# A change to a kernel

A Trainium2 kernel in raw Bass. Each change is traced through the code before it is run; then its result is given, and at the end why.

## The inputs

From the reference program:

~~~python
kernel_name = 'mk_vit_tower_d1_tok_img256_r4_409429'
~~~

The reference program's inputs, by name, type and shape:

~~~text
x: float32 [32, 64, 64, 3]
L0_tok_input_grid: float32 [64, 64, 2]
L0_tok_P_w: float32 [5, 32]
L0_tok_P_b: float32 [32]
L0_tok_spec_wr: float32 [4, 32, 32, 16, 16]
L0_tok_spec_wi: float32 [4, 32, 32, 16, 16]
L0_tok_conv_w: float32 [4, 32, 32, 3, 3]
L0_tok_conv_b: float32 [4, 32]
L0_tok_Q1_w: float32 [32, 32]
L0_tok_Q1_b: float32 [32]
L0_tok_Q2_w: float32 [32, 1]
L0_tok_Q2_b: float32 [1]
L0_attn_W: float32 [64, 64]
L0_ffn_hl_w: float32 [4, 16, 64]
L0_ffn_hl_b: float32 [4, 16]
L0_ffn_wq: float32 [4, 4, 16, 16]
L0_ffn_wk: float32 [4, 16, 16]
L0_ffn_wv: float32 [4, 16, 16]
L0_ffn_gate_w: float32 [4, 4, 64]
L0_ffn_gate_b: float32 [4, 4]
L0_ffn_ln_g: float32 [16]
L0_ffn_ln_b: float32 [16]
L0_ffn_fc1_w: float32 [16, 16]
L0_ffn_fc1_b: float32 [16]
L0_ffn_fc2_w: float32 [16, 16]
L0_ffn_fc2_b: float32 [16]
L0_ffn_fnorm_g: float32 [16]
L0_ffn_fnorm_b: float32 [16]
L0_ffn_fgate_w: float32 [4, 64]
~~~

## The kernel

This version passes the check below. Parts that the changes do not touch are left out, as marked.

~~~python
from contextlib import ExitStack
import numpy as np
import concourse.bass as bass
from concourse import mybir
F32 = mybir.dt.float32
F32R = mybir.dt.float32r
ALU = mybir.AluOpType
ACT = mybir.ActivationFunctionType
AX = mybir.AxisListType
ds = bass.ds
B, H, W = 32, 64, 64
C = 32
NL = 4
MODES = 16
G = 32
PITCH = G + 1
ROW = 2 * PITCH
AREA = PITCH * ROW
PAIRS = B // 2
HALF = G * G // 2
XIN = 20
def dft_constants():
    th = 2 * np.pi / H
    ex = np.zeros((2, 2, G, 2, 2, MODES))
    ey = np.zeros((2, 2, G, 2, 2, MODES, 2))
    iy = np.zeros((4, MODES, 2, 2, 2, 4, 16, 2))
    ix = np.zeros((4, 2, 2, 4, 2, 2, 2, 2, G))
    k, g = np.arange(MODES), np.arange(G)
    for s in range(2):
        a = th * np.outer(2 * g + s, k)
        for r in range(2):
            ex[s, r, :, r, 0] = np.cos(a)
            ex[s, r, :, r, 1] = -np.sin(a)
    for r in range(2):
        a = th * np.outer(2 * g + r, k)
        for b in range(2):
            ey[b, r, :, 0, b, :, 0] = np.cos(a)
            ey[b, r, :, 0, b, :, 1] = -np.sin(a)
            ey[b, r, :, 1, b, :, 0] = np.sin(a)
            ey[b, r, :, 1, b, :, 1] = np.cos(a)
    ih = np.arange(16)
    for q in range(4):
        for il in range(2):
            for r in range(2):
                a = th * np.outer(k, 4 * ih + 2 * il + r)
                iy[q, :, 0, 0, il, q, :, r] = np.cos(a)
                iy[q, :, 1, 0, il, q, :, r] = -np.sin(a)
                iy[q, :, 0, 1, il, q, :, r] = np.sin(a)
                iy[q, :, 1, 1, il, q, :, r] = np.cos(a)
        for kyb in range(4):
            ky = 4 * q + kyb
            w = (1.0 if ky == 0 else 2.0) / (H * W)
            for s in range(2):
                a = th * ky * (2 * g + s)
                for b in range(2):
                    for il in range(2):
                        ix[q, 0, il, kyb, b, s, il, b] = w * np.cos(a)
                        ix[q, 1, il, kyb, b, s, il, b] = -w * np.sin(a)
    parts = [ex.reshape(128, 64), ey.reshape(128, 128), iy.reshape(128, 512), ix.reshape(128, 256)]
    return np.concatenate(parts, axis=1).astype(np.float32)
def build(nc, xin_d, pw_d, pb_d, dft_d, spec_d, conv_d, convb_d, q1w_d, q1b_d, q2w_d, q2b_d, tail_d, onehot_d, causal_d, out_d):
    x_d = nc.dram_tensor("activations", [PAIRS, 128, G * ROW], F32, kind="Internal").ap()
    h_d = nc.dram_tensor("tower_out", [PAIRS, 4, 2 * G * G], F32, kind="Internal").ap()
    build_tower(nc, xin_d, pw_d, pb_d, dft_d, spec_d, conv_d, convb_d, q1w_d, q1b_d, q2w_d, q2b_d, x_d, h_d)
    build_tail(nc, h_d, tail_d, onehot_d, causal_d, out_d)
def build_tower(nc, xin_d, pw_d, pb_d, dft_d, spec_d, conv_d, convb_d, q1w_d, q1b_d, q2w_d, q2b_d, x_d, h_d):
    with ExitStack() as ctx:
        def sb(name, shape, dt=F32):
            return ctx.enter_context(nc.sbuf_tensor(name, shape, dt))
        def sem(name):
            return ctx.enter_context(nc.semaphore(name))
# ... lines 72 to 75 left out
        ix = dft[:, 704:960].rearrange("p (s n) -> p s n", s=2)
        pw = sb("pw", [128, 128])
        pb = sb("pb", [128, 1])
        q1w = sb("q1w", [128, 128])
        q1b = sb("q1b", [128, 1])
        q2w = sb("q2w", [128, 4])
        q2b = sb("q2b", [128, 1])
        conv_bias = sb("conv_bias", [128, NL])
        bias_now = sb("bias_now", [128, 1])
        conv_stage = sb("conv_stage", [128, 4, 128])
        conv_hi = sb("conv_hi", [128, 4, 128], F32R)
        conv_lo = sb("conv_lo", [128, 4, 128], F32R)
        shared = sb("shared", [128, 4 * B * C])
        xin = shared[:].rearrange("p (k m n) -> p k m n", k=2, m=2)
        x_now = sb("x_now", [128, 2, 2 * G, PITCH])
        halo = sb("halo", [128, AREA])
        halo_hi = sb("halo_hi", [128, 2, AREA], F32R)
        halo_lo = sb("halo_lo", [128, 2, AREA], F32R)
        xt = sb("xt", [128, 2 * G, C])
        ft = sb("ft", [128, 2 * MODES, C])
        spec = sb("spec", [128, 4, 2 * MODES, 4, B])
        wspec = sb("wspec", [128, 4 * MODES, 3, C])
        zt = shared[:].rearrange("p (k b o) -> p k b o", k=4, b=B)
        vt = sb("vt", [128, 2, 16, 2, C])
        biased = sb("biased", [128, 2, HALF])
        hbiased = ft[:].rearrange("p a c -> p (a c)").rearrange("p (u n) -> p u n", u=2)
        hid = xt[:].rearrange("p i c -> p (i c)").rearrange("p (u n) -> p u n", u=4)
        h_now = sb("h_now", [128, 2, HALF])
        psum = ctx.enter_context(nc.psum_tensor("psum", [128, 8, HALF], F32))
        acc = [psum[:, 0, :], psum[:, 1, :]]
        vp = psum[:, 2:4, :].rearrange("p a b -> p (a b)")
        fxp = psum[:, 4:6, :]
        ap_ = psum[:, 6, 0:256]
        yp = psum[:, 7, :]
        zp = psum[:, :, :].rearrange("p a b -> p (a b)")
        s_const = sem("s_const")
        s_const2 = sem("s_const2")
        s_zero = sem("s_zero")
        s_past = sem("s_past")
        s_zhalo = sem("s_zhalo")
        s_zxin = sem("s_zxin")
        s_zspec = sem("s_zspec")
        s_xin = [sem("s_xin0"), sem("s_xin1")]
        s_acc = sem("s_acc")
        s_bias = sem("s_bias")
        s_x = sem("s_x")
        s_store = [sem("s_store0"), sem("s_store1")]
        s_raw = sem("s_raw")
        s_hi = sem("s_hi")
        s_lo = sem("s_lo")
        s_xt = sem("s_xt")
        s_fx = sem("s_fx")
        s_ft = sem("s_ft")
        s_fy = sem("s_fy")
        s_spec = sem("s_spec")
        s_w = sem("s_w")
        s_neg = sem("s_neg")
        s_cw = sem("s_cw")
        s_cwhi = sem("s_cwhi")
# ... lines 135 to 146 left out
        parts = [slice(0, AREA // 2), slice(AREA // 2, AREA)]
        def reached(eng, which, n):
            if not (isinstance(n, int) and n <= 0):
                eng.wait_ge(which, n)
        def over_pairs(eng, pair, after=None):
            pair(0, 0, True)
            pair(1, 1, False)
            with eng.Fori(1, PAIRS // 2) as it:
                pair(it * 2, 0, False)
                pair(it * 2 + 1, 1, False)
        def over_layers(eng, layer):
            with eng.Fori(0, NL - 1) as l:
                layer(l, False)
            layer(NL - 1, True)
        @block.sync
        def _(sp):
            for dst, src in ((pw[:], pw_d), (pb[:], pb_d), (dft[:], dft_d)):
                sp.dma_start(dst, src).then_inc(s_const, 16)
            sp.wait_ge(s_zxin, 1)
            def load_pair(p, k):
                for m in range(2):
                    sp.dma_start(xin[0:XIN, k, m:m + 1, :],
                                 xin_d[:, ds(p * 2 + m, 1), :]).then_inc(s_xin[k], 16)
            load_pair(0, 0)
            load_pair(1, 1)
            for dst, src in ((q1w[:], q1w_d), (q1b[:], q1b_d), (q2w[:], q2w_d), (q2b[:], q2b_d),
                             (conv_bias[:], convb_d)):
                sp.dma_start(dst, src).then_inc(s_const2, 16)
            sp.dma_start(wspec[:, :, 1:3, :], spec_d[0]).then_inc(s_w, 16)
            sp.dma_start(conv_stage[:], conv_d[0]).then_inc(s_cw, 16)
            with sp.Fori(1, PAIRS // 2) as it:
                for k in range(2):
                    sp.wait_ge(s_acc, it * 8 + (4 * k - 4))
                    load_pair(it * 2 + k, k)
            def load_halo(p):
                for s in range(2):
                    for r in range(2):
                        n = G * ROW - (s and r)
                        off = r * ROW + s
                        d = (1 - s) * 64 + (1 - r) * 32
                        g = s * 64 + r * 32
                        sp.dma_start(halo[d:d + 32, off:off + n],
                                     x_d[ds(p, 1), g:g + 32, 0:n].rearrange("a p n -> (a p) n")
                                     ).then_inc(s_raw, 16)
            def layer(l, last):
                for k in range(2):
                    sp.wait_ge(s_store[k], (l + 1) * (16 * PAIRS // 2))
                sp.sem_inc(s_past, 1)
                sp.wait_ge(s_acc, (l + 1) * (4 * PAIRS))
                sp.wait_ge(s_zhalo, 1)
                load_halo(0)
                if not last:
                    sp.wait_ge(s_mix, l + 1)
                    sp.dma_start(wspec[:, :, 1:3, :],
                                 spec_d[ds(l + 1, 1)].rearrange("a p n t o -> (a p) n t o")).then_inc(s_w, 16)
                    sp.wait_ge(s_cwlo, l + 1)
                    sp.wait_ge(s_cwhi, l + 1)
                    sp.dma_start(conv_stage[:],
                                 conv_d[ds(l + 1, 1)].rearrange("a p s n -> (a p) s n")).then_inc(s_cw, 16)
                with sp.Fori(1, PAIRS) as p:
                    sp.wait_ge(s_hi, l * B + p * 2)
                    sp.wait_ge(s_lo, l * B + p * 2)
                    load_halo(p)
            over_layers(sp, layer)
        @block.gpsimd
        def _(pool):
            nc.gpsimd.memset(x_now[:, :, :, G:PITCH], 0.0).then_inc(s_zero, 1)
            nc.gpsimd.memset(spec[:, :, 0:MODES], 0.0).then_inc(s_zspec, 1)
            nc.gpsimd.memset(halo[:], 0.0).then_inc(s_zhalo, 1)
            def store_pair(T, p, k):
                pool.wait_ge(s_x, T * 4 + 4)
                pool.dma_start(x_d[ds(p, 1)].rearrange("a p n -> (a p) n"),
                               x_now[:, k].rearrange("p i j -> p (i j)")).then_inc(s_store[k], 16)
            def negate(l):
                pool.wait_ge(s_w, (l + 1) * 16)
                pool.sem_inc(s_past, 1)
                nc.gpsimd.tensor_scalar(wspec[:, :, 0, :], wspec[:, :, 2, :], -1.0, None,
                                        ALU.mult).then_inc(s_neg, 1)
            negate(0)
            with pool.Fori(0, PAIRS // 2) as it:
                for k in range(2):
                    store_pair(it * 2 + k, it * 2 + k, k)
            with pool.Fori(0, NL - 1) as l:
                negate(l + 1)
                with pool.Fori(0, PAIRS // 2) as it:
                    for k in range(2):
                        store_pair(l * PAIRS + (it * 2 + (k + PAIRS)), it * 2 + k, k)
            with pool.Fori(0, PAIRS // 2) as it:
                for k in range(2):
                    pool.wait_ge(s_h, it * 2 + k + 1)
                    for u in range(4):
                        pool.dma_start(h_d[ds(it * 2 + k, 1), :, HALF * u:HALF * u + HALF]
                                       .rearrange("a p n -> (a p) n"),
                                       h_now[32 * u:32 * u + 4, k, :]).then_inc(s_hst[k], 16)
            for k in range(2):
                pool.wait_ge(s_hst[k], PAIRS // 2 * 4 * 16)
                pool.wait_ge(s_store[k], NL * PAIRS // 2 * 16)
        @block.tensor
        def _(pe):
            mm = nc.tensor.matmul
            def rows_forward(T):
                pe.wait_ge(s_xt, T * 2 + 2)
                reached(pe, s_ft, T)
                for m in range(2):
                    for h in range(2):
                        z = mm(fxp[64 * m:64 * m + 64, h, :], ex, xt[:, 32 * h + m:32 * h + 32:2, :],
                               start=True, stop=True)
                z.then_inc(s_fx, 1)
            def columns_forward(T):
                pe.wait_ge(s_ft, T + 1)
                reached(pe, s_spec, T)
                for kyb in range(4):
                    for ri in range(2):
                        for h in range(2):
                            k0 = ri * MODES + 4 * kyb + 2 * h
                            z = mm(ap_[64 * h:64 * h + 64, 64 * kyb:64 * kyb + 64],
                                   ft[:, k0:k0 + 2, :].rearrange("p a c -> p (a c)"), ey[:, ri, :],
                                   start=(ri == 0), stop=(ri == 1))
                z.then_inc(s_fy, 1)
            def project(T, k, first):
                pe.wait_ge(s_xin[k], (T + (2 - k)) * 16)
                for u in range(4):
                    if not (first and u < 2):
                        pe.wait_ge(s_x, T * 4 + (u - 1))
                    mm(acc[u % 2], pw[:], xin[:, k, :, 256 * u:256 * u + 256].rearrange("p m (i j) -> p i m j", j=G),
                       start=True, stop=True).then_inc(s_acc, 1)
                    if u == 1 and not first:
                        rows_forward(T - 1)
                if not first:
                    columns_forward(T - 1)
            pe.wait_ge(s_const, 16 * 3)
            pe.wait_ge(s_zxin, 1)
            over_pairs(pe, project)
            rows_forward(PAIRS - 1)
            columns_forward(PAIRS - 1)
            pe.wait_ge(s_const2, 16 * 5)
            def mix(l):
                pe.wait_ge(s_spec, (l + 1) * PAIRS)
                pe.wait_ge(s_neg, l + 1)
                pe.wait_ge(s_x, (l + 1) * (4 * PAIRS))
                pe.sem_inc(s_past, 1)
                for kx in range(MODES):
                    for im in range(2):
                        col = (2 * kx + im) * 128
                        for ri in range(2):
                            for kyb in range(4):
                                z = mm(zp[32 * kyb:32 * kyb + 32, col:col + 128],
                                       wspec[:, kyb * MODES + kx, 1 + im - ri, :],
                                       spec[:, kyb, 2 * kx + ri].rearrange("p q b -> p (q b)"),
                                       start=(ri == 0), stop=(ri == 1))
                z.then_inc(s_mix, 1)
            def columns_back(l, p):
                for m in range(4):
                    z = mm(vp[:, 256 * m:256 * m + 256], iy[:, m, :],
                           zt[:, :, ds(p * 2, 2), :].rearrange("p k b o -> p k (b o)"), start=True, stop=True)
                z.then_inc(s_v, 1)
            def conv_units(l, p, k, units):
                T = l * PAIRS + p
                for u in units:
                    pe.wait_ge(s_x, T * 4 + (4 * PAIRS + u - 1))
                    if u == 0:
                        pe.wait_ge(s_hi, T * 2 + 2)
                        pe.wait_ge(s_lo, T * 2 + 2)
                    first = True
                    for wts, img in ((conv_hi, halo_hi), (conv_lo, halo_hi), (conv_hi, halo_lo)):
                        grid = img[:, k].rearrange("p (i j) -> p i j", j=PITCH)
                        for t in range(4):
                            di, dj = t // 2, t % 2
                            mm(acc[u % 2], wts[:, t, :], grid[:, 16 * u + 2 * di:16 * u + 2 * di + 16, dj:dj + G],
                               start=first, stop=False, skip_group_check=True)
                            first = False
                    if u == 0:
                        pe.wait_ge(s_vt, T + 1)
                    for ih in range(4):
                        for s in range(2):
                            z = mm(acc[u % 2][64 * s:64 * s + 64, 128 * ih:128 * ih + 128],
                                   vt[:, k, 4 * u + ih].rearrange("p r o -> p (r o)"), ix[:, s, :],
                                   start=False, stop=True, skip_group_check=True)
                    z.then_inc(s_acc, 1)
            def head_hidden(p, k):
                for u in range(4):
                    pe.wait_ge(s_x, p * 4 + (NL * PAIRS * 4 + u + 1))
                    if u >= 2:
                        pe.wait_ge(s_hid, p * 4 + (u - 1))
                    mm(fxp[:, u % 2, :], q1w[:], x_now[:, k, 16 * u:16 * u + 16, 0:G],
                       start=True, stop=True).then_inc(s_h1, 1)
            def head_out(p):
                pe.wait_ge(s_hid, p * 4 + 4)
                reached(pe, s_h, p)
                for u in range(4):
                    z = mm(yp[32 * u:32 * u + 4, :], q2w[:], hid[:, u, :], start=True, stop=True)
                z.then_inc(s_y, 1)
            def layer(l, last):
# ... lines 340 to 342 left out
                pe.wait_ge(s_cwlo, l + 1)
                def pair(p, k, first):
                    columns_back(l, p)
                    conv_units(l, p, k, (0, 1))
                    if last and not first:
                        head_hidden(p - 1, 1 - k)
                    elif not first:
                        rows_forward(l * PAIRS + p + (PAIRS - 1))
                    conv_units(l, p, k, (2, 3))
                    if last and not first:
                        head_out(p - 1)
                    elif not first:
                        columns_forward(l * PAIRS + p + (PAIRS - 1))
                over_pairs(pe, pair)
                if last:
                    head_hidden(PAIRS - 1, 1)
                    head_out(PAIRS - 1)
                else:
                    rows_forward(l * PAIRS + (2 * PAIRS - 1))
                    columns_forward(l * PAIRS + (2 * PAIRS - 1))
            over_layers(pe, layer)
        @block.scalar
        def _(act):
            copy = nc.scalar.activation
            def spectrum(T, b):
                act.wait_ge(s_fy, T + 1)
                for q in range(4):
                    g = slice(32 * q, 32 * q + 32)
                    z = copy(spec[g, :, :, q, ds(b, 2)],
                             ap_[g, :].rearrange("p (k b f) -> p k f b", k=4, b=2), ACT.Identity)
                z.then_inc(s_spec, 1)
            def project(T, k, first):
                for u in range(4):
                    act.wait_ge(s_acc, T * 4 + u + 1)
                    if u == 0 and not (isinstance(T, int) and T < 2):
                        act.wait_ge(s_store[k], (T - k) * 8)
                        act.wait_ge(s_xt, T * 2 - 2)
                    copy(x_now[:, k, 16 * u:16 * u + 16, 0:G],
                         acc[u % 2].rearrange("p (i j) -> p i j", j=G), ACT.Identity,
                         bias=pb[:]).then_inc(s_x, 1)
                if not first:
                    spectrum(T - 1, T * 2 - 2)
            act.wait_ge(s_const, 16 * 3)
            act.wait_ge(s_zero, 1)
            act.wait_ge(s_zspec, 2)
            over_pairs(act, project)
            spectrum(PAIRS - 1, B - 2)
            act.wait_ge(s_const2, 16 * 5)
            def split_hi(T, k, m):
                act.wait_ge(s_raw, (T + 1) * 64)
                act.wait_ge(s_acc, T * 4 + (4 * PAIRS - 4))
                copy(halo_hi[:, k, parts[m]], halo[:, parts[m]], ACT.Identity).then_inc(s_hi, 1)
            def add_bias(T, u):
                act.wait_ge(s_acc, T * 4 + (4 * PAIRS + u + 1))
                copy(biased[:, u % 2, :], acc[u % 2], ACT.Identity, bias=bias_now[:]).then_inc(s_bias, 1)
            def head_bias(p, u):
                act.wait_ge(s_h1, p * 4 + u + 1)
                copy(hbiased[:, u % 2, :], fxp[:, u % 2, :], ACT.Identity, bias=q1b[:]).then_inc(s_h1b, 1)
            def head_read(p, k, early):
                act.wait_ge(s_y, p + 1)
                if not early:
                    act.wait_ge(s_hst[k], (p - k) * 32)
                for u in range(4):
                    z = copy(h_now[32 * u:32 * u + 4, k, :], yp[32 * u:32 * u + 4, :], ACT.Identity,
                             bias=q2b[32 * u:32 * u + 4, :])
                z.then_inc(s_h, 1)
            def layer(l, last):
                act.wait_ge(s_cw, (l + 1) * 16)
                act.wait_ge(s_acc, (l + 1) * (4 * PAIRS))
                copy(conv_hi[:], conv_stage[:], ACT.Identity).then_inc(s_cwhi, 1)
                act.wait_ge(s_cwlo, l + 1)
                split_hi(l * PAIRS, 0, 0)
                split_hi(l * PAIRS, 0, 1)
                def pair(p, k, first, more=True):
                    T = l * PAIRS + p
                    add_bias(T, 0)
                    add_bias(T, 1)
                    if last and not first:
                        for u in range(4):
                            head_bias(p - 1, u)
                    if more:
                        split_hi(T + 1, 1 - k, 0)
                    add_bias(T, 2)
                    add_bias(T, 3)
                    if more:
                        split_hi(T + 1, 1 - k, 1)
                    if last and not first:
                        head_read(p - 1, 1 - k, isinstance(p, int) and p < 3)
                    elif not first:
                        spectrum(T + (PAIRS - 1), p * 2 - 2)
                pair(0, 0, True)
                pair(1, 1, False)
                with act.Fori(1, PAIRS // 2 - 1) as it:
                    pair(it * 2, 0, False)
                    pair(it * 2 + 1, 1, False)
                pair(PAIRS - 2, 0, False)
                pair(PAIRS - 1, 1, False, more=False)
                if last:
                    for u in range(4):
                        head_bias(PAIRS - 1, u)
                    head_read(PAIRS - 1, 1, False)
                else:
                    spectrum(l * PAIRS + (2 * PAIRS - 1), B - 2)
            over_layers(act, layer)
        @block.vector
        def _(dve):
            vec = nc.vector
            vec.memset(shared[:], 0.0).then_inc(s_zxin, 1)
            vec.memset(spec[:, :, MODES:2 * MODES], 0.0).then_inc(s_zspec, 1)
            def turn_x(T, k, h):
                dve.wait_ge(s_x, T * 4 + 2 * h + 2)
                reached(dve, s_fx, T)
                vec.transpose(xt[:, 32 * h:32 * h + 32, :],
                              x_now[:, k, 32 * h:32 * h + 32, 0:G]).then_inc(s_xt, 1)
            def turn_rows(T):
                dve.wait_ge(s_fx, T + 1)
                reached(dve, s_fy, T)
                vec.transpose(ft[:].rearrange("p k c -> p c k"),
                              fxp.rearrange("p a b -> p (a b)").rearrange("p (i c) -> p c i", c=C)
                              ).then_inc(s_ft, 1)
            def project(T, k, first):
                turn_x(T, k, 0)
                if not first:
                    turn_rows(T - 1)
                turn_x(T, k, 1)
            over_pairs(dve, project)
            turn_rows(PAIRS - 1)
            def split_lo(T, k, m):
                dve.wait_ge(s_hi, T * 2 + m + 1)
                dve.wait_ge(s_acc, T * 4 + (4 * PAIRS - 4))
                vec.tensor_tensor(halo_lo[:, k, parts[m]], halo[:, parts[m]], halo_hi[:, k, parts[m]].bitcast(F32),
                                  ALU.subtract).then_inc(s_lo, 1)
            def leaky(out, src, **kw):
                return vec.scalar_tensor_tensor(out=out, in0=src, scalar=0.01, in1=src, op0=ALU.mult, op1=ALU.max)
            def activate(T, l, last, p, k, u):
                dve.wait_ge(s_bias, T * 4 + u + 1)
                if u == 0:
                    early = isinstance(p, int) and p < 2
                    if not last or early:
                        dve.wait_ge(s_store[k], (T + (PAIRS - k)) * 8)
                    else:
                        dve.wait_ge(s_h1, p * 4 - 4)
                leaky(x_now[:, k, 16 * u:16 * u + 16, 0:G],
                      biased[:, u % 2, :].rearrange("p (i j) -> p i j", j=G)).then_inc(s_x, 1)
            def head_activate(p, u):
                dve.wait_ge(s_h1b, p * 4 + u + 1)
                reached(dve, s_y, p)
                leaky(hid[:, u, :], hbiased[:, u % 2, :]).then_inc(s_hid, 1)
            dve.wait_ge(s_const2, 16 * 5)
            def layer(l, last):
                dve.wait_ge(s_cwhi, l + 1)
                vec.tensor_copy(bias_now[:], conv_bias[:, ds(l, 1)])
                vec.tensor_tensor(conv_lo[:], conv_stage[:], conv_hi[:].bitcast(F32),
                                  ALU.subtract).then_inc(s_cwlo, 1)
                split_lo(l * PAIRS, 0, 0)
                split_lo(l * PAIRS, 0, 1)
                dve.wait_ge(s_mix, l + 1)
                dve.wait_ge(s_acc, (l + 1) * (4 * PAIRS))
                for q in range(4):
                    vec.transpose(zt[:, q], zp.rearrange("p (f q b) -> p q b f", q=4, b=B)[:, q]).then_inc(s_zt, 1)
                def pair(p, k, first, more=True):
                    T = l * PAIRS + p
                    dve.wait_ge(s_v, T + 1)
                    dve.wait_ge(s_acc, T * 4 + (4 * PAIRS - 4))
                    vec.transpose(vt[:, k].rearrange("p h r o -> p (h r) o").rearrange("p y o -> p o y"),
                                  vp.rearrange("p (f o) -> p o f", o=C)).then_inc(s_vt, 1)
                    activate(T, l, last, p, k, 0)
                    activate(T, l, last, p, k, 1)
                    if not last:
                        turn_x(T + PAIRS, k, 0)
                        if not first:
                            turn_rows(T + (PAIRS - 1))
                    elif not first:
                        for u in range(4):
                            head_activate(p - 1, u)
                    if more:
                        split_lo(T + 1, 1 - k, 0)
                    activate(T, l, last, p, k, 2)
                    activate(T, l, last, p, k, 3)
                    if more:
                        split_lo(T + 1, 1 - k, 1)
                    if not last:
                        turn_x(T + PAIRS, k, 1)
                pair(0, 0, True)
                pair(1, 1, False)
                with dve.Fori(1, PAIRS // 2 - 1) as it:
                    pair(it * 2, 0, False)
                    pair(it * 2 + 1, 1, False)
                pair(PAIRS - 2, 0, False)
                pair(PAIRS - 1, 1, False, more=False)
                if last:
                    for u in range(4):
# ... lines 535 to 538 left out
NH, NE, D = 4, 4, 16
TOKENS = B * H // 128 * W
NEG = -1e30
TAIL = [("ident", 128), ("w_attn", 128), ("hl", 128), ("hl_b", 1), ("wq", 256), ("wk", 64), ("wvi", 128),
        ("kmask", 4), ("vmask", 4), ("gate", 32), ("gate_b", 16), ("fc1", 128), ("fc1_b", D), ("fc2", 128),
        ("fc2_b", D), ("ln_g", D), ("ln_b", D), ("fnorm_g", D), ("fnorm_b", D), ("fgate", 8), ("fold", 64)]
def build_tail(nc, h_d, tail_d, onehot_d, causal_d, out_d):
    with ExitStack() as ctx:
        def sb(name, shape, dt=F32):
            return ctx.enter_context(nc.sbuf_tensor(name, shape, dt))
        def sem(name):
            return ctx.enter_context(nc.semaphore(name))
# ... lines 551 to 580 left out
        psum = ctx.enter_context(nc.psum_tensor("t_psum", [128, 8, 512], F32))
        bank = lambda a, n=1: psum[:, a:a + n, :].rearrange("p a b -> p (a b)")
        s_load = sem("t_load")
        s_const = sem("t_const")
        s_zero = sem("t_zero")
# ... lines 586 to 621 left out
        s_stored = sem("t_stored")
        def reached(eng, which, n):
            if n > 0:
                eng.wait_ge(which, n)
        block = ctx.enter_context(nc.Block())
        CHUNK = 8
        @block.sync
        def _(sp):
            for b2 in range(2):
                for s in range(2):
                    for r in range(2):
                        rows = slice(64 * b2 + r, 64 * b2 + 64, 2)
                        sp.dma_start(h_in[rows, :, s, :],
                                     h_d[:, 2 * s + r, :].rearrange("b (i m j) -> i b m j", m=2, j=G)[:, :, b2, :]
                                     ).then_inc(s_load, 16)
            sp.dma_start(consts[:], tail_d).then_inc(s_const, 16)
            sp.dma_start(lq[64:128].rearrange("p b e s -> p b (e s)"), onehot_d).then_inc(s_const, 16)
            sp.dma_start(kr[64:128].rearrange("p b n t -> p b (n t)"), causal_d).then_inc(s_const, 16)
            sp.wait_ge(s_out, 1)
            for b2 in range(2):
                sp.dma_start(out_d[b2:B:2].rearrange("b y x -> y b x"),
                             h1[64 * b2:64 * b2 + 64]).then_inc(s_stored, 16)
            sp.wait_ge(s_stored, 32)
        @block.gpsimd
        def _(pool):
            nc.gpsimd.memset(ebd[:], 0.0).then_inc(s_zero, 1)
        @block.tensor
        def _(pe):
            mm = nc.tensor.matmul
            def turn(src, n, free=None):
                pe.wait_ge(s_norm, n)
                if free:
                    pe.wait_ge(*free)
                for k in range(8):
                    t = nc.tensor.transpose(bank(0, 2)[:, 128 * k:128 * k + 128],
                                            src[:, 2 * k:2 * k + 2, :].rearrange("p a b -> p (a b)"), ident)
                t.then_inc(s_turn, 1)
                pe.wait_ge(s_turned, n)
            pe.wait_ge(s_const, 48)
            turn(z, 1)
            for h in range(2):
# ... lines 663 to 681 left out
            for k in range(4):
                mm(bank(2 + k)[0:64, :], c["hl"][:, 64 * (k // 2):64 * (k // 2) + 64],
                   zT[:, 4 * (k % 2):4 * (k % 2) + 4, :], start=True, stop=True).then_inc(s_mm, 1)
            pe.wait_ge(s_mc, 4)
            toks = lambda k: sxT[:, CHUNK * k:CHUNK * k + CHUNK, :]
            for k in range(4):
                for e in range(NE):
# ... lines 689 to 691 left out
                    mm(bank((6 + e) % 8)[0:64, :], c["wq"][0:64, 64 * e:64 * e + 64], toks(k),
                       start=True, stop=True).then_inc(s_mm, 1)
                mm(bank(2 + k)[0:64, :], c["wk"][0:64, :], toks(k), start=True, stop=True).then_inc(s_mm, 1)
            pe.wait_ge(s_vc, 4)
            for k in range(8):
# ... lines 697 to 760 left out
        def _(act):
            copy = nc.scalar.activation
            def root(n, m):
                act.wait_ge(s_var, n)
                copy(small[:, 3, 0:m], small[:, 2, 0:m], ACT.Sqrt).then_inc(s_std, 1)
            def turned(n):
                act.wait_ge(s_turn, n)
                copy(zT[:].rearrange("p a b -> p (a b)"), bank(0, 2), ACT.Identity).then_inc(s_turned, 1)
            act.wait_ge(s_const, 48)
            root(1, 16)
            turned(1)
            act.wait_ge(s_dif, 1)
            act.wait_ge(s_zero, 1)
            for b2 in range(2):
                g = slice(64 * b2, 64 * b2 + 64)
# ... lines 776 to 778 left out
            act.wait_ge(s_tr, 1)
            copy(ebdT[:].rearrange("p a b -> p (a b)"), bank(0, 4), ACT.Identity).then_inc(s_trc, 1)
            root(2, 16)
            turned(2)
# ... lines 783 to 787 left out
            for k in range(4):
                for e in range(NE):
                    act.wait_ge(s_mm, 4 + 5 * k + e + 1)
                    copy(lq[0:64, CHUNK * k:CHUNK * k + CHUNK, e, :],
                         bank((6 + e) % 8)[0:64, :].rearrange("p (b s) -> p b s", s=H),
                         ACT.Identity).then_inc(s_mc, 1)
            for i in range(B + 4):
                if i < B:
                    act.wait_ge(s_df, i + 1)
                    if i >= 2:
                        act.wait_ge(s_pt, i - 1)
                    copy(prob[:, i % 2, :], dif[:, i % 2, :], ACT.Exp, scale=float(D) ** 0.5).then_inc(s_pr, 1)
                if 1 <= i <= B:
                    j = i - 1
                    act.wait_ge(s_pt, j + 1)
                    if j >= 2:
                        act.wait_ge(s_av, j - 1)
                    copy(probT[:, j % 2, :], bank(2 + j % 2), ACT.Identity).then_inc(s_pc, 1)
                if i >= 4:
                    j = i - 4
                    act.wait_ge(s_qt, j + 1)
                    if j >= 2:
                        act.wait_ge(s_g, j - 1)
                    copy(qT[:, j % 2, :], bank(6)[:, 0:128], ACT.Identity).then_inc(s_qc, 1)
            act.wait_ge(s_gd, 1)
            copy(gs[:], gs[:], ACT.Exp).then_inc(s_ge, 1)
            root(3, 64)
            turned(3)
# ... lines 816 to 822 left out
        def _(dve):
            vec = nc.vector
            chain = [0]
            def link(ins):
                chain[0] += 1
                ins.then_inc(s_dve, 1)
                dve.wait_ge(s_dve, chain[0])
            def wide(a, n):
                return a.unsqueeze(2).to_broadcast([128, a.shape[1], n])
            def normalise(src, out, n, m, eps, count, last=True):
                total, mean, var, root, inv = (small[:, k, 0:m] for k in range(5))
                cen = xc[:].rearrange("p a b -> p (a b)").rearrange("p (m n) -> p m n", n=n)
# ... lines 835 to 847 left out
            def link_free(ins):
                link(ins)
# ... lines 850 to 868 left out
            normalise(h1[:], z[:], W, 16, 1e-5, 2)
            dve.wait_ge(s_const, 48)
            for k in range(4):
                dve.wait_ge(s_mm, 4 + 5 * k + 5)
# ... lines 873 to 887 left out
            for i in range(B + 2):
                if i < B:
# ... lines 890 to 894 left out
                    vec.tensor_tensor(dif[:, i % 2, :].rearrange("p (a t) -> p a t", t=H), s4,
                                      wide(small[:, i % 2, 0:8], H), ALU.subtract).then_inc(s_df, 1)
                if i >= 2:
                    j = i - 2
# ... lines 899 to 922 left out
            link(vec.tensor_reduce(gm, g3, AX.X, ALU.max))
            vec.tensor_tensor(g3, g3, wide(gm, NE), ALU.subtract).then_inc(s_gd, 1)
            dve.wait_ge(s_ge, 1)
            link(vec.tensor_reduce(gm, g3, AX.X, ALU.add))
# ... lines 927 to 969 left out
            link(vec.tensor_reduce(fm, lg, AX.X, ALU.max))
            vec.tensor_tensor(fl, lg, wide(fm, NH), ALU.subtract).then_inc(s_fe, 1)
            dve.wait_ge(s_fee, 1)
            link(vec.tensor_reduce(fm, fl, AX.X, ALU.add))
# ... lines 974 to 977 left out
def tail_inputs(t):
    t = {k: np.asarray(v) for k, v in t.items()}
    def diag(w, n, rows=128):
        a, b = w.shape
        out = np.zeros((rows, n * b), np.float32)
        for k in range(n):
            out[a * k:a * k + a, b * k:b * k + b] = w
        return out
    def heads(ws, rows=128):
        a, b = ws[0].shape
        out = np.zeros((rows, len(ws) * b), np.float32)
        for k, w in enumerate(ws):
            out[a * k:a * k + a, b * k:b * k + b] = w
        return out
# ... lines 992 to 1017 left out
    row = lambda a: np.tile(a.reshape(1, -1), (128, 1))
# ... lines 1019 to 1024 left out
    p["fold"] = np.tile(np.eye(64, dtype=np.float32), (2, 1))
    onehot = np.tile(np.eye(64, dtype=np.float32)[:, None, :], (1, B, NE)).reshape(64, B, NE * H)
    causal = np.where(np.tri(H, dtype=bool), 0.0, NEG).astype(np.float32)
    causal = np.tile(causal[:, None, :], (1, B, NH)).reshape(64, B, NH * H)
    return {"tail": np.concatenate([p[n] for n, _ in TAIL], axis=1), "onehot": onehot, "causal": causal}
def tower_inputs(t):
    x = np.ascontiguousarray(t["x"])
    grid = np.ascontiguousarray(t["L0_tok_input_grid"])
    xin = np.empty((2, 2, 5, B, G, G), np.float32)
    xin[:, :, 0:2] = grid.reshape(G, 2, G, 2, 2).transpose(3, 1, 4, 0, 2)[:, :, :, None]
    xin[:, :, 2:5] = x.reshape(B, G, 2, G, 2, 3).transpose(4, 2, 5, 0, 1, 3)
    def per_pixel(w, rows=128):
        n, m = w.shape
        out = np.zeros((rows, 4 * m), np.float32)
        for g in range(4):
            out[n * g:n * g + n, m * g:m * g + m] = w
        return out
    conv_w = np.asarray(t["L0_tok_conv_w"])
    conv = np.zeros((NL, 2, 2, C, 2, 2, 2, 2, C), np.float32)
    for di in range(2):
        for dj in range(2):
            for r1 in range(2):
                for s1 in range(2):
                    for r in range(2):
                        for s in range(2):
                            ky, kx = 2 * di + r1 - r, 2 * dj + s1 - s
                            if 0 <= ky < 3 and 0 <= kx < 3:
                                conv[:, s1, r1, :, di, dj, s, r, :] = conv_w[:, :, :, ky, kx].transpose(0, 2, 1)
    spec = np.stack([np.asarray(t["L0_tok_spec_wr"]), np.asarray(t["L0_tok_spec_wi"])])
    spec = spec.reshape(2, NL, C, C, MODES, 4, 4).transpose(1, 6, 2, 5, 4, 0, 3)
    four = lambda b: np.tile(np.asarray(b).reshape(-1), 4).reshape(128, 1)
    return {
        "xin": xin.reshape(XIN, B, G * G),
        "pw": per_pixel(np.asarray(t["L0_tok_P_w"])),
        "pb": four(t["L0_tok_P_b"]),
        "dft": dft_constants(),
        "spec": np.ascontiguousarray(spec).reshape(NL, 128, 4 * MODES, 2, C),
        "conv": conv.reshape(NL, 128, 4, 128),
        "convb": np.ascontiguousarray(np.tile(np.asarray(t["L0_tok_conv_b"]), (1, 4)).T),
        "q1w": per_pixel(np.asarray(t["L0_tok_Q1_w"])),
        "q1b": four(t["L0_tok_Q1_b"]),
        "q2w": per_pixel(np.asarray(t["L0_tok_Q2_w"])),
        "q2b": np.tile(np.asarray(t["L0_tok_Q2_b"]).reshape(-1), 128).reshape(128, 1),
    }
def kernel(**inputs):
    import concourse.bacc as bacc
    from concourse.bass_utils import run_bass_kernel_spmd
    nc = bacc.Bacc("TRN2", target_bir_lowering=False, num_devices=1)
    laid = {**tower_inputs(inputs), **tail_inputs(inputs)}
    arrays, args = {}, []
    for name, a in laid.items():
        arrays[f"in_{name}"] = np.ascontiguousarray(a)
        args.append(nc.dram_tensor(f"in_{name}", a.shape, mybir.dt.from_np(a.dtype), kind="ExternalInput").ap())
    args.append(nc.dram_tensor("out", (B, H, W), F32, kind="ExternalOutput").ap())
# ... lines 1079 to 1082 left out
~~~

## The check

Each version is built for the chip and then run in the instruction-level simulator with its race detector on. The run must end, and the outputs must be finite and agree with the reference within bounds. A version can fail by a data race, a semaphore race, a deadlock, NaN or inf, wrong values, a read of memory that it has not written, or a refusal by the build. The simulator fills memory that was never written with NaN and refuses most reads of bytes that still belong to an earlier tile.

## Change 1, to the kernel above

~~~diff
--- before.py
+++ after.py
@@ -91,6 +91,8 @@
         halo = sb("halo", [128, AREA])
         halo_hi = sb("halo_hi", [128, 2, AREA], F32R)
         halo_lo = sb("halo_lo", [128, 2, AREA], F32R)
+        xin_part = [halo_hi[:, k, 0:2 * G * G].rearrange("p (m n) -> p m n", m=2) for k in range(2)]
+        pw_part = sb("pw_part", [128, 128], F32R)
         xt = sb("xt", [128, 2 * G, C])
         ft = sb("ft", [128, 2 * MODES, C])
         spec = sb("spec", [128, 4, 2 * MODES, 4, B])
@@ -116,6 +118,9 @@
         s_zxin = sem("s_zxin")
         s_zspec = sem("s_zspec")
         s_xin = [sem("s_xin0"), sem("s_xin1")]
+        s_pw = sem("s_pw")
+        s_xhi = sem("s_xhi")
+        s_xlo = sem("s_xlo")
         s_acc = sem("s_acc")
         s_bias = sem("s_bias")
         s_x = sem("s_x")
@@ -162,11 +167,10 @@
         def _(sp):
             for dst, src in ((pw[:], pw_d), (pb[:], pb_d), (dft[:], dft_d)):
                 sp.dma_start(dst, src).then_inc(s_const, 16)
-            sp.wait_ge(s_zxin, 1)
+            sp.wait_ge(s_zxin, 2)
             def load_pair(p, k):
-                for m in range(2):
-                    sp.dma_start(xin[0:XIN, k, m:m + 1, :],
-                                 xin_d[:, ds(p * 2 + m, 1), :]).then_inc(s_xin[k], 16)
+                for g in range(4):
+                    sp.dma_start(xin[32 * g:32 * g + XIN, k], xin_d[:, ds(p * 2, 2), :]).then_inc(s_xin[k], 16)
             load_pair(0, 0)
             load_pair(1, 1)
             for dst, src in ((q1w[:], q1w_d), (q1b[:], q1b_d), (q2w[:], q2w_d), (q2b[:], q2b_d),
@@ -176,7 +180,8 @@
             sp.dma_start(conv_stage[:], conv_d[0]).then_inc(s_cw, 16)
             with sp.Fori(1, PAIRS // 2) as it:
                 for k in range(2):
-                    sp.wait_ge(s_acc, it * 8 + (4 * k - 4))
+                    sp.wait_ge(s_xhi, it * 2 + (k - 1))
+                    sp.wait_ge(s_xlo, it * 2 + (k - 1))
                     load_pair(it * 2 + k, k)
             def load_halo(p):
                 for s in range(2):
@@ -210,8 +215,8 @@
             over_layers(sp, layer)
         @block.gpsimd
         def _(pool):
+            nc.gpsimd.memset(xin[:, 0], 0.0).then_inc(s_zxin, 1)
             nc.gpsimd.memset(x_now[:, :, :, G:PITCH], 0.0).then_inc(s_zero, 1)
-            nc.gpsimd.memset(spec[:, :, 0:MODES], 0.0).then_inc(s_zspec, 1)
             nc.gpsimd.memset(halo[:], 0.0).then_inc(s_zhalo, 1)
             def store_pair(T, p, k):
                 pool.wait_ge(s_x, T * 4 + 4)
@@ -222,10 +227,25 @@
                 pool.sem_inc(s_past, 1)
                 nc.gpsimd.tensor_scalar(wspec[:, :, 0, :], wspec[:, :, 2, :], -1.0, None,
                                         ALU.mult).then_inc(s_neg, 1)
+            def input_lo(p, k):
+                pool.wait_ge(s_xhi, p + 1)
+                reached(pool, s_xlo, p)
+                nc.gpsimd.tensor_tensor(xin_part[k][64:128], xin[64:128, k], xin_part[k][64:128].bitcast(F32),
+                                        ALU.subtract).then_inc(s_xlo, 1)
+            pool.wait_ge(s_zhalo, 1)
+            pool.wait_ge(s_zero, 1)
+            input_lo(0, 0)
+            input_lo(1, 1)
+            pool.wait_ge(s_xlo, 2)
+            nc.gpsimd.memset(spec[:, :, 0:MODES], 0.0).then_inc(s_zspec, 1)
+            pool.wait_ge(s_zspec, 1)
+            store_pair(0, 0, 0)
+            with pool.Fori(1, PAIRS // 2) as it:
+                for k in range(2):
+                    input_lo(it * 2 + k, k)
+                    store_pair(it * 2 + (k - 1), it * 2 + (k - 1), 1 - k)
+            store_pair(PAIRS - 1, PAIRS - 1, 1)
             negate(0)
-            with pool.Fori(0, PAIRS // 2) as it:
-                for k in range(2):
-                    store_pair(it * 2 + k, it * 2 + k, k)
             with pool.Fori(0, NL - 1) as l:
                 negate(l + 1)
                 with pool.Fori(0, PAIRS // 2) as it:
@@ -264,18 +284,18 @@
                                    start=(ri == 0), stop=(ri == 1))
                 z.then_inc(s_fy, 1)
             def project(T, k, first):
-                pe.wait_ge(s_xin[k], (T + (2 - k)) * 16)
+                pe.wait_ge(s_xlo, T + 1)
                 for u in range(4):
                     if not (first and u < 2):
                         pe.wait_ge(s_x, T * 4 + (u - 1))
-                    mm(acc[u % 2], pw[:], xin[:, k, :, 256 * u:256 * u + 256].rearrange("p m (i j) -> p i m j", j=G),
+                    mm(acc[u % 2], pw_part[:], xin_part[k][:, :, 256 * u:256 * u + 256].rearrange("p m (i j) -> p i m j", j=G),
                        start=True, stop=True).then_inc(s_acc, 1)
                     if u == 1 and not first:
                         rows_forward(T - 1)
                 if not first:
                     columns_forward(T - 1)
             pe.wait_ge(s_const, 16 * 3)
-            pe.wait_ge(s_zxin, 1)
+            pe.wait_ge(s_pw, 2)
             over_pairs(pe, project)
             rows_forward(PAIRS - 1)
             columns_forward(PAIRS - 1)
@@ -371,7 +391,12 @@
                     z = copy(spec[g, :, :, q, ds(b, 2)],
                              ap_[g, :].rearrange("p (k b f) -> p k f b", k=4, b=2), ACT.Identity)
                 z.then_inc(s_spec, 1)
-            def project(T, k, first):
+            def input_hi(p, k, after):
+                act.wait_ge(s_xin[k], (p + (2 - k)) * 32)
+                if after:
+                    act.wait_ge(s_acc, p * 4 - 4)
+                copy(xin_part[k], xin[:, k], ACT.Identity).then_inc(s_xhi, 1)
+            def project(T, k, first, more=True):
                 for u in range(4):
                     act.wait_ge(s_acc, T * 4 + u + 1)
                     if u == 0 and not (isinstance(T, int) and T < 2):
@@ -380,12 +405,24 @@
                     copy(x_now[:, k, 16 * u:16 * u + 16, 0:G],
                          acc[u % 2].rearrange("p (i j) -> p i j", j=G), ACT.Identity,
                          bias=pb[:]).then_inc(s_x, 1)
+                if more:
+                    input_hi(T + 2, k, True)
                 if not first:
                     spectrum(T - 1, T * 2 - 2)
             act.wait_ge(s_const, 16 * 3)
+            copy(pw_part[:], pw[:], ACT.Identity).then_inc(s_pw, 1)
+            act.wait_ge(s_zxin, 2)
+            input_hi(0, 0, False)
+            input_hi(1, 1, False)
             act.wait_ge(s_zero, 1)
+            project(0, 0, True)
             act.wait_ge(s_zspec, 2)
-            over_pairs(act, project)
+            project(1, 1, False)
+            with act.Fori(1, PAIRS // 2 - 1) as it:
+                project(it * 2, 0, False)
+                project(it * 2 + 1, 1, False)
+            project(PAIRS - 2, 0, False, more=False)
+            project(PAIRS - 1, 1, False, more=False)
             spectrum(PAIRS - 1, B - 2)
             act.wait_ge(s_const2, 16 * 5)
             def split_hi(T, k, m):
@@ -447,8 +484,7 @@
         @block.vector
         def _(dve):
             vec = nc.vector
-            vec.memset(shared[:], 0.0).then_inc(s_zxin, 1)
-            vec.memset(spec[:, :, MODES:2 * MODES], 0.0).then_inc(s_zspec, 1)
+            vec.memset(xin[:, 1], 0.0).then_inc(s_zxin, 1)
             def turn_x(T, k, h):
                 dve.wait_ge(s_x, T * 4 + 2 * h + 2)
                 reached(dve, s_fx, T)
@@ -465,7 +501,18 @@
                 if not first:
                     turn_rows(T - 1)
                 turn_x(T, k, 1)
-            over_pairs(dve, project)
+            dve.wait_ge(s_const, 16 * 3)
+            dve.wait_ge(s_pw, 1)
+            for g in (32, 96):
+                z = vec.tensor_tensor(pw_part[g:g + 32, :], pw[g:g + 32, :], pw_part[g:g + 32, :].bitcast(F32),
+                                      ALU.subtract)
+            z.then_inc(s_pw, 1)
+            project(0, 0, True)
+            vec.memset(spec[:, :, MODES:2 * MODES], 0.0).then_inc(s_zspec, 1)
+            project(1, 1, False)
+            with dve.Fori(1, PAIRS // 2) as it:
+                project(it * 2, 0, False)
+                project(it * 2 + 1, 1, False)
             turn_rows(PAIRS - 1)
             def split_lo(T, k, m):
                 dve.wait_ge(s_hi, T * 2 + m + 1)
@@ -1055,7 +1102,7 @@
     four = lambda b: np.tile(np.asarray(b).reshape(-1), 4).reshape(128, 1)
     return {
         "xin": xin.reshape(XIN, B, G * G),
-        "pw": per_pixel(np.asarray(t["L0_tok_P_w"])),
+        "pw": np.tile(per_pixel(np.asarray(t["L0_tok_P_w"]), 32), (4, 1)),
         "pb": four(t["L0_tok_P_b"]),
         "dft": dft_constants(),
         "spec": np.ascontiguousarray(spec).reshape(NL, 128, 4 * MODES, 2, C),
~~~

### Trace

1. Hunks in order.
   - New view `xin_part[k]` on `halo_hi[:, k, 0:2048]`, and new buffer `pw_part` [128,128] F32R.
   - New semaphores `s_pw`, `s_xhi`, `s_xlo`.
   - SP: waits `s_zxin` 2; `load_pair` issues four DMAs per pair; the reload gate becomes `s_xhi`/`s_xlo`.
   - Pool: memset of `xin[:, 0]`; the spec memset moves later; adds `input_lo`, interleaves the stores, moves `negate(0)` after them.
   - PE: waits `s_xlo` and `s_pw`; matmul operands become F32R.
   - ACT: adds the `pw_part` copy and `input_hi`; the loop is peeled at both ends.
   - DVE: memset of `xin[:, 1]`; subtracts for `pw_part`; the spec memset follows `project(0, 0, True)`.
   - Host: `pw` is tiled four times.

2. Space. Printed tower buffers: constants and small tensors 4912 B (dft taken as 960 columns, its declaration being left out), conv 6144, shared 16384, x_now 16896, halo 8712, halo_hi and halo_lo 34848, xt 8192, ft 4096, spec 65536, wspec 24576, vt 8192, biased 4096, h_now 4096: 206680 B. `pw_part` adds 512, giving 207192 B. The Trainium skill's SBUF page gives about 208 KiB usable, 212992 B, leaving about 5800 B. It fits.

3. Shapes. `shared` has 4096 columns, so `xin[:, k]` is [128,2,1024]. AREA is 33*66 = 2178, so 0:2048 is within one k row and the view is [128,2,1024]. The DMA destination `xin[32 * g:32 * g + XIN, k]` is [20,2,1024], equal to the source. The moving operand is 8*2*32 = 512 columns, one bank. Sound.

4. Arithmetic. `per_pixel(w, 32)` fills 20 of 32 rows, and the tiling gives four copies. ACT rounds all of `pw`; DVE turns quadrants 32 and 96 into remainders. ACT rounds all of `xin`; Pool turns 64:128 into remainders. The groups give hi*hi, lo_w*hi_x, hi_w*lo_x and lo*lo, whose sum is the full product. Rows 20..31 of each group are zero through the two memsets, which both precede the loads by `sp.wait_ge(s_zxin, 2)`. Values look right.

5. Operand rules. The DVE subtracts have both SBUF inputs in the same quadrant. Pool touches SBUF only. PE reads `pw_part` after `pe.wait_ge(s_pw, 2)`: ACT gives the first count, and DVE gives the second only after its own `s_pw` 1 wait. That order is forced, so the partial wait on `s_pw` is unambiguous.

6. Input counts. Each pair adds 4*16 = 64. ACT waits `(p + (2 - k)) * 32`: p=0 gives 64, p=1,k=1 gives 64, p=2,k=0 gives 128, p=15,k=1 gives 512, which is eight loads. Reload at it=1,k=0 waits xhi and xlo 1, so pair 0 is consumed by both readers; it=4,k=1 waits 8, pair 7 consumed; it=7,k=1 waits 14, pair 13 consumed. Correct.

7. Can `input_hi` overwrite an operand in use? For pair p it waits `s_acc` p*4-4; p=2 gives 4, pair 0 finished; p=15 gives 56, pair 13 finished. The matmuls waited for `s_xlo`, so Pool's older write is also ordered. Pool writes pair p only after `s_xhi` p+1, and PE reads after `s_xlo` p+1. No data race here.

8. Later users. `split_hi` for layer 0 follows `act.wait_ge(s_acc, (l + 1) * (4 * PAIRS))` = 64, so all projection reads of `halo_hi` are done. DVE writes `zt` over `shared` only after `s_acc` 64, which implies `s_xlo` 16. Both aliases close.

9. Deadlock? Pool runs lo(0), lo(1), spec memset, store(0), lo(2), store(1), lo(3), store(2). store(0) needs `s_x` 4, from ACT project 0. lo(2) needs `s_xhi` 3, issued at the end of ACT project 0. store(1) needs `s_x` 8, which needs PE project 1 and `s_xlo` 2. ACT project 4 needs store(2), behind lo(3), whose hi comes from ACT project 1. At it=7,k=1 Pool does lo(15) and store(14), then store(15). ACT's loop handles T=2..13 and prepares up to 15; 14 and 15 have `more=False`. `negate(0)` comes after, still before PE's mix needs `s_neg`. ACT project 1 waits `s_zspec` 2, whose DVE half needs only `s_x` 4. No cycle.

10. `s_zspec` now has a partial wait. Pool's memset does `.then_inc(s_zspec, 1)` and then `pool.wait_ge(s_zspec, 1)`. DVE's memset of the other half also does `.then_inc(s_zspec, 1)`, after `project(0, 0, True)`. Is the DVE increment ordered behind Pool's wait? DVE needs `s_x` 4, from ACT, from PE's first four matmuls, from `s_xlo` 1. Pool gives `s_xlo` 1 before its second subtract and its spec memset. So nothing in DVE's chain includes Pool's spec memset or wait.

11. Can DVE come first? Pool, after lo(0), still has a subtract of 2048 columns and a memset of 4*16*128 = 8192 columns. Meanwhile PE, ACT and DVE can finish pair 0; DVE's own memset is also 8192 columns. Either increment may take `s_zspec` from 0 to 1, so Pool's wait can be met by DVE's. ACT's wait for 2 needs both and is unaffected, hence the data stay right. The wait itself is ambiguous: two engines' unordered increments can satisfy it.

12. Do other waits share this? `s_zxin` has two producers, but the printed waits ask for the total 2. `s_zero`, `s_zhalo`, `s_xhi` and `s_xlo` have one producer each. `s_past` is raised on several engines; its waits, if any, are not printed. Only the `s_zspec` wait for 1 stands out.

13. Weighing. Data, values and progress all trace clean. The one fault is `pool.wait_ge(s_zspec, 1)` against DVE's independent increment, unordered on every schedule. A race detector that judges by ordering should report a semaphore race early in the projection phase; the residual doubt is whether it accepts the wait when Pool's own increment comes first. Left-out parts of kernel and layer do not bear on this.

Verdict before the run: it fails with a semaphore race (chance of passing: 27 in 100).

### Result

The version failed with a semaphore race.

~~~text
SemaphoreRace: Pool (I-235) waits for semaphore $106 s_zspec >= 1, which can be met by DVE (I-3015) (incremented it to 1) and also by Pool (I-233) (incremented it to 2): on hardware the wait may pass after either.
~~~

## Trying a fix

Step 10 found this fault: the message names `pool.wait_ge(s_zspec, 1)` (I-235), with Pool's memset (I-233) and DVE's memset (I-3015) as rival increments. Waiting for the total of 2 counts both, and still holds `input_lo(2)`, which starts at partition 64, behind Pool's partition-0 memset.

~~~diff
--- before.py
+++ after.py
@@ -239,5 +239,5 @@
             pool.wait_ge(s_xlo, 2)
             nc.gpsimd.memset(spec[:, :, 0:MODES], 0.0).then_inc(s_zspec, 1)
-            pool.wait_ge(s_zspec, 1)
+            pool.wait_ge(s_zspec, 2)
             store_pair(0, 0, 0)
             with pool.Fori(1, PAIRS // 2) as it:
~~~

A count of 2 is reached only after both memsets, so no order of increments is ambiguous. The new risk is a cycle, but DVE's memset needs only `s_x` 4, from pair 0, and Pool supplies `s_xlo` 1 and its own memset before waiting. `store_pair(0, 0, 0)` already needs `s_x` 4. A second fault hidden by the early stop, perhaps in the aliased `halo_hi` or a left-out line, is the main doubt; a pass is likely. Chance of passing: 85 in 100.

The patched version passed the check.

The run confirms that waiting for the total removes the ambiguity without a deadlock in the simulator; the patched version was not run on a chip. The patch adds more order than needed: it gives up the overlap of Pool's first store with DVE's spec memset.

## Why change 1 failed

The message supplies the deciding rule: a wait that either of two unordered increments can meet is refused. Before the change there were two producers as well, but the only printed wait was ACT's for the total.

After its wait Pool stores `x_now`, subtracts on `xin` and later negates `wspec`, none of which touches `spec`, and ACT's wait for 2 still guards `spec` itself. The wait has another use: it holds `input_lo(2)`, whose Q7 cores are counted from partition 64, behind the memset, whose cores are counted from partition 0. If DVE's increment lets the wait pass early, two cores can work on the same 16 partitions at once, which is a real hazard on trn2. So the fault is not one of the checker alone; neither version was run on a chip.

The trace in hindsight. The forecast before the first run was right, and steps 10 and 11 decided it. Step 11's "the data stay right" holds for the bytes of `spec`, but it and step 13's "trace clean" leave out the Q7 cores of the memset and of `input_lo(2)`, which only this wait keeps apart. Step 2 assumed the width of `dft`, whose declaration is left out; with it the space sum recounts to 207192 B. Step 13's doubt, whether the checker accepts the case where Pool's increment comes first, stays open, since DVE came first in the failing run. The patched version keeps the input split, the aliases and the store order that steps 3 to 9 closed, which supports them in the simulator only.

To carry over. When a change adds a wait for a partial count on a semaphore that two engines raise, check that the other engine's increment is ordered after that wait or after the increments that the wait counts; a wait for the full total needs no such order.
